# A change to a kernel

A Trainium2 kernel in raw Bass. Each change is traced through the code before it is run; then its result is given, and at the end why.

## The kernel

This version passes the check below.

~~~python
from contextlib import ExitStack
import concourse.bass as bass
from concourse import mybir
F32 = mybir.dt.float32
BF16 = mybir.dt.bfloat16
I16 = mybir.dt.int16
I32 = mybir.dt.int32
ALU = mybir.AluOpType
ACT = mybir.ActivationFunctionType
P = 128
D = 128
TABLE_ROWS = [1000, 1250, 12500, 1250, 125000, 1250, 12500, 1000, 1000, 1250, 1000, 12500, 1250,
              12500, 1000, 1250, 12500, 1000, 1000, 1000, 12500, 1250, 1000, 1000, 1250, 1000]
SELECTED = [0, 7, 8, 10, 14]
FETCHED = [f for f in range(len(TABLE_ROWS)) if f not in SELECTED]
SLOTS = [0] + [1 + f for f in SELECTED] + [1 + f for f in FETCHED]
F = len(SLOTS)
K_MAX = (F - 1) // 2
PAIRS = F * (F - 1) // 2
ZC = 3
ZK = PAIRS // ZC
SUB = 32
QUADS = P // SUB
ROWS = 1000
CHUNKS = 8
CR = ROWS // CHUNKS
PARTS = 3
NS = len(SELECTED)
NF = len(FETCHED)
S0 = 1 + NS
GROUP = 4
GROUPS = [(s, min(s + GROUP, F)) for s in range(S0, F, GROUP)]
NG = len(GROUPS)
TURNS = NG + 1
GRAMS = 4
GB = SUB // GRAMS
def pair_rows():
    first = {}
    n = D
    for a in range(F):
        for b in range(a + 1, F):
            first[a, b] = n
            n += 1
    rows = []
    for k in range(1, K_MAX + 1):
        for f in range(F):
            a, b = SLOTS[f], SLOTS[(f + k) % F]
            rows.append(first[min(a, b), max(a, b)])
    return rows
def tower(nc, dense_t, ids_fetched, ids_selected, tables, w1_pairs, w1_dense, w2, w3, b1, b2, out):
    B = dense_t.shape[1]
    H1 = w1_dense.shape[2]
    H2 = w2.shape[1]
    C1, C2 = H1 // P, H2 // P
    N = 2 * P
    NP = B // N
    MLPS = C1 + C2 + 1
    assert C1 == GRAMS and MLPS == 2 * GRAMS - 1 and NS <= GRAMS + 1
    with ExitStack() as ctx:
        def sb(name, shape, dt):
            return ctx.enter_context(nc.sbuf_tensor(name, shape, dt))
        def psum(name, shape):
            return ctx.enter_context(nc.psum_tensor(name, shape, F32))
        def sem(name):
            return ctx.enter_context(nc.semaphore(name))
        ident = sb("ident", [P, P], F32)
        row_i = sb("row_i", [CR, CHUNKS], I32)
        row_id = sb("row_id", [CR, CHUNKS], F32)
        w1z = sb("w1z", [ZK, ZC, H1], F32)
        w1ab = sb("w1ab", [P, 2, H1], F32)
        w1d = sb("w1d", [P, H1], F32)
        w2s = sb("w2s", [P, C1, H2], F32)
        w3s = sb("w3s", [P, C2], F32)
        b1s = sb("b1s", [P, C1], F32)
        b2s = sb("b2s", [P, C2], F32)
        rest = sb("rest", [CR, NS, CHUNKS * D], F32)
        parts = sb("parts", [CR, NS, PARTS, CHUNKS * D], BF16)
        idx = sb("idx", [P, 2, NF], I32)
        rows = sb("rows", [P, 2, NF, D], F32)
        ids_b = sb("ids_b", [CR, NS, N], I32)
        ids_s = sb("ids_s", [CR, NS, N], I16)
        onehot = sb("onehot", [CR, NS, CHUNKS, N], BF16)
        staged = sb("staged", [P, S0, N], F32)
        feat = sb("feat", [P, 2, P, SUB], F32)
        gram = sb("gram", [P, 2, F, SUB], F32)
        z = sb("z", [P, 2, F + K_MAX, SUB], F32)
        pairs = sb("pairs", [P, 2, K_MAX, F], F32)
        zt = sb("zt", [P, ZC + 1, N], F32)
        h1 = sb("h1", [P, C1, N], F32)
        h2 = sb("h2", [P, C2, N], F32)
        y = sb("y", [1, B], F32)
        turn_ps = psum("turn_ps", [P, 2, 512])
        gram_ps = psum("gram_ps", [P, 2, GB * P])
        pick_ps = psum("pick_ps", [P, 512])[:, 0:N]
        mlp_ps = psum("mlp_ps", [P, 512])[:, 0:N]
        ids_in = [sem(f"ids_in{u}") for u in range(2)]
        rows_in = [[sem(f"rows_in{u}_{g}") for g in range(NG)] for u in range(2)]
        ids_b_in = sem("ids_b_in")
        staged_in = sem("staged_in")
        zt_in = sem("zt_in")
        table_in = [sem(f"table_in{o}") for o in range(NS)]
        w1z_in = sem("w1z_in")
        w1ab_in = sem("w1ab_in")
        mlp_in = sem("mlp_in")
        y_out = sem("y_out")
        pool_passed = sem("pool_passed")
        sp_passed = sem("sp_passed")
        ident_zero = sem("ident_zero")
        ident_done = sem("ident_done")
        row_i_done = sem("row_i_done")
        row_id_done = sem("row_id_done")
        feat_zero = sem("feat_zero")
        w1d_done = sem("w1d_done")
        act_part = sem("act_part")
        dve_rest = sem("dve_rest")
        turned = sem("turned")
        turn_taken = sem("turn_taken")
        staged_taken = sem("staged_taken")
        ids_s_done = sem("ids_s_done")
        onehot_done = sem("onehot_done")
        picked = sem("picked")
        pick_taken = sem("pick_taken")
        grammed = sem("grammed")
        gram_taken = sem("gram_taken")
        z_done = sem("z_done")
        pairs_done = sem("pairs_done")
        layer = sem("layer")
        layer_taken = sem("layer_taken")
        rows_free = TURNS * 2
        block = ctx.enter_context(nc.Block())
        @block.sync
        def _(sp):
            def load_ids(i, u):
                sp.dma_start(idx[:, u, :], ids_fetched[bass.ds(i * N + u * P, P), :])\
                    .then_inc(ids_in[u], 16)
            def load_ids_b(i):
                sp.dma_start(ids_b[:, :, :], ids_selected[:, bass.ds(i * N, N)]
                             .rearrange("(a t) n -> a t n", a=1).to_broadcast([CR, NS, N]))\
                    .then_inc(ids_b_in, 16)
            def load_dense(i):
                sp.dma_start(staged[:, 0, :], dense_t[:, bass.ds(i * N, N)]).then_inc(staged_in, 16)
            def load_zt(i):
                sp.dma_start(zt[:, ZC, :], dense_t[:, bass.ds(i * N, N)]).then_inc(zt_in, 16)
            for u in range(2):
                load_ids(0, u)
            for o in range(NS):
                sp.dma_start(rest[:, o, :], tables[SELECTED[o]].rearrange("(r c) d -> r (c d)", c=CHUNKS))\
                    .then_inc(table_in[o], 16)
            load_ids_b(0)
            load_dense(0)
            load_zt(0)
            sp.dma_start(w1z[:, :, :], w1_pairs.rearrange("(c k) n -> k c n", c=ZC)).then_inc(w1z_in, 16)
            sp.dma_start(w1ab[:, :, :], w1_dense.rearrange("a k n -> k a n")).then_inc(w1ab_in, 16)
            sp.dma_start(w2s[:, :, :], w2.rearrange("(c k) n -> k c n", c=C1)).then_inc(mlp_in, 16)
            sp.dma_start(w3s[:, :], w3).then_inc(mlp_in, 16)
            sp.dma_start(b1s[:, :], b1).then_inc(mlp_in, 16)
            sp.dma_start(b2s[:, :], b2).then_inc(mlp_in, 16)
            sp.wait_ge(ids_s_done, 1)
            load_ids_b(1)
            def refill(i):
                for u in range(2):
                    sp.wait_ge(rows_in[u][NG - 1], (i + 1) * (16 * (GROUPS[-1][1] - GROUPS[-1][0])))
                    sp.sem_inc(sp_passed, 1)
                    load_ids(i + 1, u)
                    if u == 0:
                        sp.wait_ge(staged_taken, 2 * i + 2)
                        sp.sem_inc(sp_passed, 1)
                        load_dense(i + 1)
                sp.wait_ge(layer, i * MLPS + C1)
                sp.sem_inc(sp_passed, 1)
                load_zt(i + 1)
            with sp.Fori(0, NP - 2) as i:
                refill(i)
                sp.wait_ge(ids_s_done, i + 2)
                sp.sem_inc(sp_passed, 1)
                load_ids_b(i + 2)
            refill(NP - 2)
            sp.wait_ge(layer_taken, NP * MLPS + 1)
            sp.dma_start(out.rearrange("b a -> a b"), y[:, :]).then_inc(y_out, 16)
            sp.wait_ge(y_out, 16)
        @block.gpsimd
        def _(pool):
            pool.memset(ident[:, :], 0.0).then_inc(ident_zero, 1)
            pool.wait_ge(ident_zero, 1)
            pool.affine_select(out=ident[:, :], in_=ident[:, :], compare_op=ALU.not_equal, fill=1.0,
                               base=0, pattern=[[-1, P]], channel_multiplier=1).then_inc(ident_done, 1)
            pool.iota(row_i[:, :], pattern=[[1, CHUNKS]], base=0, channel_multiplier=CHUNKS)\
                .then_inc(row_i_done, 1)
            with pool.Fori(0, NP) as i:
                for u in range(2):
                    pool.wait_ge(ids_in[u], i * 16 + 16)
                    pool.sem_inc(pool_passed, 1)
                    for g, (a, b) in enumerate(GROUPS):
                        pool.wait_ge(turned, i * (2 * TURNS) + (u * TURNS + g + 1))
                        pool.sem_inc(pool_passed, 1)
                        for s in range(a, b):
                            n = s - S0
                            pool.indirect_dma_start(
                                rows[:, u, n, :], None, tables[FETCHED[n]],
                                bass.IndirectOffsetOnAxis(ap=idx[:, u, n:n + 1], axis=0))\
                                .then_inc(rows_in[u][g], 16)
        @block.tensor
        def _(pe):
            def turn_rows(i, u):
                for g, (a, b) in enumerate(GROUPS):
                    n = u * TURNS + g
                    pe.wait_ge(rows_in[u][g], i * (16 * (b - a)) + 16 * (b - a))
                    pe.wait_ge(turn_taken, i * (2 * TURNS) + n + 1)
                    for s in range(a, b):
                        t = pe.transpose(turn_ps[:, n % 2, (s - a) * P:(s - a + 1) * P],
                                         rows[:, u, s - S0, :], ident[:, :])
                    t.then_inc(turned, 1)
            def gram_blocks(i, u, c):
                if c == 0:
                    pe.wait_ge(turn_taken, i * (2 * TURNS) + (u * TURNS + NG + 2))
                pe.wait_ge(gram_taken, i * (2 * GRAMS) + (u * GRAMS + c + 1))
                for k in range(GB):
                    j = c * GB + k
                    m = pe.matmul(gram_ps[:, c % 2, k * P:k * P + QUADS * F]
                                  .rearrange("p (s g) -> p s g", s=QUADS),
                                  feat[:, u, j * QUADS:(j + 1) * QUADS, :].rearrange("d s f -> d (s f)"),
                                  feat[:, u, j * QUADS:(j + 1) * QUADS, 0:F],
                                  start=True, stop=True)
                m.then_inc(grammed, 1)
            def turn_pairs(i, u):
                n = u * TURNS + NG
                pe.wait_ge(pairs_done, i * 2 + u + 1)
                pe.wait_ge(turn_taken, i * (2 * TURNS) + n + 1)
                flat = pairs[:, u, :, :].rearrange("p k f -> p (k f)")
                for c in range(ZC):
                    t = pe.transpose(turn_ps[0:ZK, n % 2, c * P:(c + 1) * P],
                                     flat[:, c * ZK:(c + 1) * ZK], ident[:, :])
                t.then_inc(turned, 1)
            def pick(i, o):
                pe.wait_ge(onehot_done, i * NS + (o + 1))
                pe.wait_ge(pick_taken, i * NS + (o + 1))
                for c in range(CHUNKS):
                    for q in range(PARTS):
                        m = pe.matmul(pick_ps, parts[:, o, q, c * D:(c + 1) * D],
                                      onehot[:, o, c, :], start=(c == 0 and q == 0),
                                      stop=(c == CHUNKS - 1 and q == PARTS - 1))
                m.then_inc(picked, 1)
            def mlp(i, n):
                pe.wait_ge(layer_taken, i * MLPS + (n + 1))
                if n == 0:
                    pe.wait_ge(turn_taken, i * (2 * TURNS) + (2 * TURNS + 2))
                    pe.wait_ge(zt_in, i * 16 + 16)
                if n < C1:
                    for c in range(ZC):
                        pe.matmul(mlp_ps, w1z[:, c, n * P:(n + 1) * P], zt[0:ZK, c, :],
                                  start=(c == 0), stop=False)
                    h = pe.matmul(mlp_ps, w1d[:, n * P:(n + 1) * P], zt[:, ZC, :],
                                  start=False, stop=True)
                elif n < C1 + C2:
                    m = n - C1
                    for c in range(C1):
                        h = pe.matmul(mlp_ps, w2s[:, c, m * P:(m + 1) * P], h1[:, c, :],
                                      start=(c == 0), stop=(c == C1 - 1))
                else:
                    for c in range(C2):
                        h = pe.matmul(mlp_ps[0:1, :], w3s[:, c:c + 1], h2[:, c, :],
                                      start=(c == 0), stop=(c == C2 - 1))
                h.then_inc(layer, 1)
            pe.sem_inc(turned, rows_free)
            pe.wait_ge(ident_done, 1)
            for o in range(NS):
                pe.wait_ge(act_part, (PARTS - 1) * NS + o + 1)
                pick(0, o)
            pe.wait_ge(w1z_in, 16)
            pe.wait_ge(w1d_done, 1)
            pe.wait_ge(mlp_in, 64)
            def pair(i, first=False, last=False):
                turn_rows(i, 0)
                for c in range(GRAMS):
                    gram_blocks(i, 0, c)
                    if not first:
                        mlp(i - 1, c)
                if not last:
                    pick(i + 1, 0)
                turn_pairs(i, 0)
                turn_rows(i, 1)
                for c in range(GRAMS):
                    gram_blocks(i, 1, c)
                    if not first and c > 0:
                        mlp(i - 1, GRAMS + c - 1)
                    if not last and c + 1 < NS:
                        pick(i + 1, c + 1)
                turn_pairs(i, 1)
            pair(0, first=True)
            with pe.Fori(1, NP - 1) as i:
                pair(i)
            pair(NP - 1, last=True)
            for n in range(MLPS):
                mlp(NP - 1, n)
        @block.vector
        def _(dve):
            def make_onehot(i, first=False):
                dve.wait_ge(ids_b_in, i * 16 + 16)
                dve.tensor_copy(ids_s[:, :, :], ids_b[:, :, :]).then_inc(ids_s_done, 1)
                dve.wait_ge(ids_s_done, i + 1)
                for o in range(NS):
                    if not first:
                        dve.wait_ge(picked, (i - 1) * NS + (o + 1))
                    for c in range(CHUNKS):
                        t = dve.tensor_scalar(onehot[:, o, c, :], ids_s[:, o, :], row_id[:, c:c + 1],
                                              None, ALU.is_equal)
                    t.then_inc(onehot_done, 1)
            def place_staged(i, u):
                dve.wait_ge(pick_taken, i * NS + (NS + 1))
                dve.wait_ge(staged_in, i * 16 + 16)
                dve.tensor_copy(feat[:, u, :, 0:S0].rearrange("d p s -> d s p"),
                                staged[:, :, u * P:(u + 1) * P]).then_inc(staged_taken, 1)
            def place_rows(i, u):
                for g, (a, b) in enumerate(GROUPS):
                    n = u * TURNS + g
                    dve.wait_ge(turned, i * (2 * TURNS) + (rows_free + n + 1))
                    dve.tensor_copy(feat[:, u, :, a:b].rearrange("d p s -> d s p"),
                                    turn_ps[:, n % 2, 0:(b - a) * P].rearrange("d (s p) -> d s p", p=P))\
                        .then_inc(turn_taken, 1)
            def make_z(i, u):
                dve.wait_ge(gram_taken, i * (2 * GRAMS) + ((u + 1) * GRAMS + 2))
                dve.transpose(z[:, u, 0:F, :], gram[:, u, :, :])
                dve.transpose(z[:, u, F:F + K_MAX, :], gram[:, u, 0:K_MAX, :]).then_inc(z_done, 1)
                dve.wait_ge(z_done, i * 2 + (u + 3))
                flat = z[:, u, :, :].rearrange("p g f -> p (g f)")
                diagonals = bass.AP(flat.tensor, flat.offset + SUB,
                                    [list(flat.ap[0]), [SUB, K_MAX], [SUB + 1, F]])
                dve.tensor_copy(pairs[:, u, :, :], diagonals).then_inc(pairs_done, 1)
            def place_pairs(i, u):
                n = u * TURNS + NG
                dve.wait_ge(turned, i * (2 * TURNS) + (rows_free + n + 1))
                dve.tensor_copy(zt[0:ZK, 0:ZC, u * P:(u + 1) * P].rearrange("k c (j s) -> k c s j", s=QUADS),
                                turn_ps[0:ZK, n % 2, 0:ZC * P].rearrange("k (c s j) -> k c s j", c=ZC, s=QUADS))\
                    .then_inc(turn_taken, 1)
            dve.sem_inc(turn_taken, 2)
            dve.sem_inc(z_done, 2)
            for u in range(2):
                dve.memset(feat[:, u, :, F:SUB], 0.0).then_inc(feat_zero, 1)
            dve.wait_ge(row_i_done, 1)
            dve.tensor_copy(row_id[:, :], row_i[:, :]).then_inc(row_id_done, 1)
            dve.wait_ge(row_id_done, 1)
            make_onehot(0, first=True)
            for q in range(PARTS - 1):
                for o in range(NS):
                    dve.wait_ge(act_part, q * NS + o + 1)
                    dve.tensor_tensor(rest[:, o, :], rest[:, o, :], parts[:, o, q, :], ALU.subtract)\
                        .then_inc(dve_rest, 1)
            dve.wait_ge(w1ab_in, 16)
            dve.tensor_tensor(w1d[:, :], w1ab[:, 0, :], w1ab[:, 1, :], ALU.add).then_inc(w1d_done, 1)
            def pair(i, last):
                for u in range(2):
                    place_staged(i, u)
                place_rows(i, 0)
                if not last:
                    make_onehot(i + 1)
                make_z(i, 0)
                place_pairs(i, 0)
                place_rows(i, 1)
                make_z(i, 1)
                place_pairs(i, 1)
            with dve.Fori(0, NP - 1) as i:
                pair(i, False)
            pair(NP - 1, True)
        @block.scalar
        def _(act):
            def keep_grams(i, u, c):
                if c == 0:
                    act.wait_ge(z_done, i * 2 + (u + 1))
                act.wait_ge(grammed, i * (2 * GRAMS) + (u * GRAMS + c + 1))
                blocks = gram_ps[:, c % 2, :].rearrange("p (j x) -> p j x", j=GB)
                for s in range(QUADS):
                    q = slice(s * SUB, (s + 1) * SUB)
                    t = act.activation(gram[q, u, :, c * GB:(c + 1) * GB].rearrange("p g j -> p j g"),
                                       blocks[q, :, s * F:(s + 1) * F], ACT.Copy)
                t.then_inc(gram_taken, 1)
            def keep_pick(i, o):
                act.wait_ge(picked, i * NS + (o + 1))
                act.activation(staged[:, 1 + o, :], pick_ps, ACT.Copy).then_inc(pick_taken, 1)
            def keep_mlp(i, n):
                act.wait_ge(layer, i * MLPS + (n + 1))
                if n < C1:
                    t = act.activation(h1[:, n, :], mlp_ps, ACT.Relu, bias=b1s[:, n:n + 1])
                elif n < C1 + C2:
                    m = n - C1
                    t = act.activation(h2[:, m, :], mlp_ps, ACT.Relu, bias=b2s[:, m:m + 1])
                else:
                    t = act.activation(y[:, bass.ds(i * N, N)], mlp_ps[0:1, :], ACT.Copy)
                t.then_inc(layer_taken, 1)
            act.sem_inc(gram_taken, 2)
            act.sem_inc(pick_taken, 1)
            act.sem_inc(layer_taken, 1)
            for q in range(PARTS):
                for o in range(NS):
                    if q == 0:
                        act.wait_ge(table_in[o], 16)
                    else:
                        act.wait_ge(dve_rest, (q - 1) * NS + o + 1)
                    act.activation(parts[:, o, q, :], rest[:, o, :], ACT.Copy).then_inc(act_part, 1)
            act.wait_ge(mlp_in, 64)
            for o in range(NS):
                keep_pick(0, o)
            def pair(i, first=False, last=False):
                for c in range(GRAMS):
                    keep_grams(i, 0, c)
                    if not first:
                        keep_mlp(i - 1, c)
                if not last:
                    act.wait_ge(staged_taken, i * 2 + 2)
                    keep_pick(i + 1, 0)
                for c in range(GRAMS):
                    keep_grams(i, 1, c)
                    if not first and c > 0:
                        keep_mlp(i - 1, GRAMS + c - 1)
                    if not last and c + 1 < NS:
                        keep_pick(i + 1, c + 1)
            pair(0, first=True)
            with act.Fori(1, NP - 1) as i:
                pair(i)
            pair(NP - 1, last=True)
            for n in range(MLPS):
                keep_mlp(NP - 1, n)
def kernel(**inputs):
    import numpy as np
    import concourse.bacc as bacc
    from concourse.bass_utils import run_bass_kernel_spmd as run
    a = {k: np.asarray(v) for k, v in inputs.items()}
    ids, w1 = a["ids"], a["W_top1"]
    arrays = {
        "dense_t": a["r_dense_output"].T,
        "ids_fetched": ids[:, FETCHED],
        "ids_selected": ids[:, SELECTED].T,
        "w1_pairs": w1[pair_rows()],
        "w1_dense": np.stack([w1[:D], w1[D + PAIRS:]]),
        "w2": a["W_top2"],
        "w3": a["W_top3"].reshape(-1, P).T,
        "b1": a["b_top1"].reshape(-1, P).T,
        "b2": a["b_top2"].reshape(-1, P).T,
    }
    arrays |= {f"tbl_{f}": a[f"tbl_{f}"] for f in range(len(TABLE_ROWS))}
    arrays = {k: np.ascontiguousarray(v) for k, v in arrays.items()}
    nc = bacc.Bacc("TRN2", target_bir_lowering=False, num_devices=1)
    ap = {k: nc.dram_tensor(k, v.shape, mybir.dt.from_np(v.dtype), kind="ExternalInput").ap()
          for k, v in arrays.items()}
    out = nc.dram_tensor("y_out_dram", (ids.shape[0], 1), F32, kind="ExternalOutput").ap()
    tower(nc, ap["dense_t"], ap["ids_fetched"], ap["ids_selected"],
          [ap[f"tbl_{f}"] for f in range(len(TABLE_ROWS))], ap["w1_pairs"], ap["w1_dense"],
          ap["w2"], ap["w3"], ap["b1"], ap["b2"], out)
    return run(nc, [arrays], core_ids=[0]).results[0]["y_out_dram"]
~~~

## The check

Each version is built for the chip and then run in the instruction-level simulator with its race detector on. The run must end, and the outputs must be finite and agree with the reference within bounds. A version can fail by a data race, a semaphore race, a deadlock, NaN or inf, wrong values, a read of memory that it has not written, or a refusal by the build. The simulator fills memory that was never written with NaN and refuses most reads of bytes that still belong to an earlier tile.

## Change 1, to the kernel above

~~~diff
--- before.py
+++ after.py
@@ -31,8 +31,12 @@
 GROUP = 4
 GROUPS = [(s, min(s + GROUP, F)) for s in range(S0, F, GROUP)]
 NG = len(GROUPS)
+GRAMS = 4
 TURNS = NG + 1
-GRAMS = 4
+def group_turn(t, g):
+    return t * TURNS + (g if g < GRAMS else g + 1)
+def pairs_turn(t, last=False):
+    return (t + 1) * TURNS + (0 if last else GRAMS)
 GB = SUB // GRAMS
 def pair_rows():
     first = {}
@@ -47,6 +51,8 @@
             a, b = SLOTS[f], SLOTS[(f + k) % F]
             rows.append(first[min(a, b), max(a, b)])
     return rows
+def part_order():
+    return [(q, k - q) for k in range(NS + PARTS - 1) for q in range(PARTS) if 0 <= k - q < NS]
 def tower(nc, dense_t, ids_fetched, ids_selected, tables, w1_pairs, w1_dense, w2, w3, b1, b2, out):
     B = dense_t.shape[1]
     H1 = w1_dense.shape[2]
@@ -157,24 +163,36 @@
             sp.dma_start(b2s[:, :], b2).then_inc(mlp_in, 16)
             sp.wait_ge(ids_s_done, 1)
             load_ids_b(1)
-            def refill(i):
-                for u in range(2):
-                    sp.wait_ge(rows_in[u][NG - 1], (i + 1) * (16 * (GROUPS[-1][1] - GROUPS[-1][0])))
-                    sp.sem_inc(sp_passed, 1)
-                    load_ids(i + 1, u)
-                    if u == 0:
-                        sp.wait_ge(staged_taken, 2 * i + 2)
-                        sp.sem_inc(sp_passed, 1)
-                        load_dense(i + 1)
-                sp.wait_ge(layer, i * MLPS + C1)
+            last_group = 16 * (GROUPS[-1][1] - GROUPS[-1][0])
+            def next_ids(i, u):
+                sp.wait_ge(rows_in[u][NG - 1], i * last_group + last_group)
                 sp.sem_inc(sp_passed, 1)
-                load_zt(i + 1)
-            with sp.Fori(0, NP - 2) as i:
-                refill(i)
+                load_ids(i + 1, u)
+            def next_dense(i):
+                sp.wait_ge(staged_taken, i * 2 + 2)
+                sp.sem_inc(sp_passed, 1)
+                load_dense(i + 1)
+            def next_ids_b(i):
                 sp.wait_ge(ids_s_done, i + 2)
                 sp.sem_inc(sp_passed, 1)
                 load_ids_b(i + 2)
-            refill(NP - 2)
+            def pair(i):
+                next_ids(i, 0)
+                next_dense(i)
+                next_ids(i, 1)
+                sp.wait_ge(layer, i * MLPS - (MLPS - C1))
+                sp.sem_inc(sp_passed, 1)
+                load_zt(i)
+            next_ids(0, 0)
+            next_dense(0)
+            next_ids(0, 1)
+            next_ids_b(0)
+            with sp.Fori(1, NP - 2) as i:
+                pair(i)
+                next_ids_b(i)
+            pair(NP - 2)
+            sp.wait_ge(layer, (NP - 2) * MLPS + C1)
+            load_zt(NP - 1)
             sp.wait_ge(layer_taken, NP * MLPS + 1)
             sp.dma_start(out.rearrange("b a -> a b"), y[:, :]).then_inc(y_out, 16)
             sp.wait_ge(y_out, 16)
@@ -191,7 +209,7 @@
                     pool.wait_ge(ids_in[u], i * 16 + 16)
                     pool.sem_inc(pool_passed, 1)
                     for g, (a, b) in enumerate(GROUPS):
-                        pool.wait_ge(turned, i * (2 * TURNS) + (u * TURNS + g + 1))
+                        pool.wait_ge(turned, i * (2 * TURNS) + (u * TURNS + g + 2))
                         pool.sem_inc(pool_passed, 1)
                         for s in range(a, b):
                             n = s - S0
@@ -201,18 +219,19 @@
                                 .then_inc(rows_in[u][g], 16)
         @block.tensor
         def _(pe):
-            def turn_rows(i, u):
-                for g, (a, b) in enumerate(GROUPS):
-                    n = u * TURNS + g
-                    pe.wait_ge(rows_in[u][g], i * (16 * (b - a)) + 16 * (b - a))
-                    pe.wait_ge(turn_taken, i * (2 * TURNS) + n + 1)
-                    for s in range(a, b):
-                        t = pe.transpose(turn_ps[:, n % 2, (s - a) * P:(s - a + 1) * P],
-                                         rows[:, u, s - S0, :], ident[:, :])
-                    t.then_inc(turned, 1)
+            def turn_rows(i, u, g, n=None):
+                a, b = GROUPS[g]
+                n = group_turn(u, g) if n is None else n
+                pe.wait_ge(rows_in[u][g], i * (16 * (b - a)) + 16 * (b - a))
+                pe.wait_ge(turn_taken, i * (2 * TURNS) + (n + 1))
+                for s in range(a, b):
+                    t = pe.transpose(turn_ps[:, n % 2, (s - a) * P:(s - a + 1) * P],
+                                     rows[:, u, s - S0, :], ident[:, :])
+                t.then_inc(turned, 1)
             def gram_blocks(i, u, c):
                 if c == 0:
-                    pe.wait_ge(turn_taken, i * (2 * TURNS) + (u * TURNS + NG + 2))
+                    pe.wait_ge(turn_taken, i * (2 * TURNS) + (group_turn(u, NG - 1) + 3))
+                    pe.wait_ge(staged_taken, i * 2 + (u + 1))
                 pe.wait_ge(gram_taken, i * (2 * GRAMS) + (u * GRAMS + c + 1))
                 for k in range(GB):
                     j = c * GB + k
@@ -222,8 +241,8 @@
                                   feat[:, u, j * QUADS:(j + 1) * QUADS, 0:F],
                                   start=True, stop=True)
                 m.then_inc(grammed, 1)
-            def turn_pairs(i, u):
-                n = u * TURNS + NG
+            def turn_pairs(i, u, last=False):
+                n = pairs_turn(u, last)
                 pe.wait_ge(pairs_done, i * 2 + u + 1)
                 pe.wait_ge(turn_taken, i * (2 * TURNS) + n + 1)
                 flat = pairs[:, u, :, :].rearrange("p k f -> p (k f)")
@@ -240,10 +259,10 @@
                                       onehot[:, o, c, :], start=(c == 0 and q == 0),
                                       stop=(c == CHUNKS - 1 and q == PARTS - 1))
                 m.then_inc(picked, 1)
-            def mlp(i, n):
+            def mlp(i, n, last=False):
                 pe.wait_ge(layer_taken, i * MLPS + (n + 1))
                 if n == 0:
-                    pe.wait_ge(turn_taken, i * (2 * TURNS) + (2 * TURNS + 2))
+                    pe.wait_ge(turn_taken, i * (2 * TURNS) + (pairs_turn(1, last) + 3))
                     pe.wait_ge(zt_in, i * 16 + 16)
                 if n < C1:
                     for c in range(ZC):
@@ -261,62 +280,72 @@
                         h = pe.matmul(mlp_ps[0:1, :], w3s[:, c:c + 1], h2[:, c, :],
                                       start=(c == 0), stop=(c == C2 - 1))
                 h.then_inc(layer, 1)
-            pe.sem_inc(turned, rows_free)
+            pe.sem_inc(turned, rows_free + 1)
             pe.wait_ge(ident_done, 1)
-            for o in range(NS):
-                pe.wait_ge(act_part, (PARTS - 1) * NS + o + 1)
-                pick(0, o)
+            order = part_order()
+            for k in range(max(NS, NG)):
+                if k < NG:
+                    turn_rows(0, 0, k, n=k + 1)
+                if k < NS:
+                    pe.wait_ge(act_part, order.index((PARTS - 1, k)) + 1)
+                    pick(0, k)
             pe.wait_ge(w1z_in, 16)
             pe.wait_ge(w1d_done, 1)
             pe.wait_ge(mlp_in, 64)
             def pair(i, first=False, last=False):
-                turn_rows(i, 0)
                 for c in range(GRAMS):
                     gram_blocks(i, 0, c)
                     if not first:
                         mlp(i - 1, c)
+                    turn_rows(i, 1, c)
                 if not last:
                     pick(i + 1, 0)
                 turn_pairs(i, 0)
-                turn_rows(i, 1)
+                for g in range(GRAMS, NG):
+                    turn_rows(i, 1, g)
                 for c in range(GRAMS):
                     gram_blocks(i, 1, c)
+                    if not last and c + 1 < NS:
+                        pick(i + 1, c + 1)
                     if not first and c > 0:
                         mlp(i - 1, GRAMS + c - 1)
-                    if not last and c + 1 < NS:
-                        pick(i + 1, c + 1)
-                turn_pairs(i, 1)
+                    if not last:
+                        turn_rows(i + 1, 0, c)
+                turn_pairs(i, 1, last)
+                if not last:
+                    for g in range(GRAMS, NG):
+                        turn_rows(i + 1, 0, g)
             pair(0, first=True)
             with pe.Fori(1, NP - 1) as i:
                 pair(i)
             pair(NP - 1, last=True)
             for n in range(MLPS):
-                mlp(NP - 1, n)
+                mlp(NP - 1, n, last=True)
         @block.vector
         def _(dve):
-            def make_onehot(i, first=False):
+            def convert_ids(i):
                 dve.wait_ge(ids_b_in, i * 16 + 16)
                 dve.tensor_copy(ids_s[:, :, :], ids_b[:, :, :]).then_inc(ids_s_done, 1)
+            def make_onehot(i, o, first=False):
                 dve.wait_ge(ids_s_done, i + 1)
-                for o in range(NS):
-                    if not first:
-                        dve.wait_ge(picked, (i - 1) * NS + (o + 1))
-                    for c in range(CHUNKS):
-                        t = dve.tensor_scalar(onehot[:, o, c, :], ids_s[:, o, :], row_id[:, c:c + 1],
-                                              None, ALU.is_equal)
-                    t.then_inc(onehot_done, 1)
+                if not first:
+                    dve.wait_ge(picked, i * NS - (NS - o - 1))
+                for c in range(CHUNKS):
+                    t = dve.tensor_scalar(onehot[:, o, c, :], ids_s[:, o, :], row_id[:, c:c + 1],
+                                          None, ALU.is_equal)
+                t.then_inc(onehot_done, 1)
             def place_staged(i, u):
                 dve.wait_ge(pick_taken, i * NS + (NS + 1))
                 dve.wait_ge(staged_in, i * 16 + 16)
                 dve.tensor_copy(feat[:, u, :, 0:S0].rearrange("d p s -> d s p"),
                                 staged[:, :, u * P:(u + 1) * P]).then_inc(staged_taken, 1)
-            def place_rows(i, u):
-                for g, (a, b) in enumerate(GROUPS):
-                    n = u * TURNS + g
-                    dve.wait_ge(turned, i * (2 * TURNS) + (rows_free + n + 1))
-                    dve.tensor_copy(feat[:, u, :, a:b].rearrange("d p s -> d s p"),
-                                    turn_ps[:, n % 2, 0:(b - a) * P].rearrange("d (s p) -> d s p", p=P))\
-                        .then_inc(turn_taken, 1)
+            def place_rows(i, u, g, n=None):
+                a, b = GROUPS[g]
+                n = group_turn(u, g) if n is None else n
+                dve.wait_ge(turned, i * (2 * TURNS) + (rows_free + n + 1))
+                dve.tensor_copy(feat[:, u, :, a:b].rearrange("d p s -> d s p"),
+                                turn_ps[:, n % 2, 0:(b - a) * P].rearrange("d (s p) -> d s p", p=P))\
+                    .then_inc(turn_taken, 1)
             def make_z(i, u):
                 dve.wait_ge(gram_taken, i * (2 * GRAMS) + ((u + 1) * GRAMS + 2))
                 dve.transpose(z[:, u, 0:F, :], gram[:, u, :, :])
@@ -326,41 +355,58 @@
                 diagonals = bass.AP(flat.tensor, flat.offset + SUB,
                                     [list(flat.ap[0]), [SUB, K_MAX], [SUB + 1, F]])
                 dve.tensor_copy(pairs[:, u, :, :], diagonals).then_inc(pairs_done, 1)
-            def place_pairs(i, u):
-                n = u * TURNS + NG
+            def place_pairs(i, u, last=False):
+                n = pairs_turn(u, last)
                 dve.wait_ge(turned, i * (2 * TURNS) + (rows_free + n + 1))
                 dve.tensor_copy(zt[0:ZK, 0:ZC, u * P:(u + 1) * P].rearrange("k c (j s) -> k c s j", s=QUADS),
                                 turn_ps[0:ZK, n % 2, 0:ZC * P].rearrange("k (c s j) -> k c s j", c=ZC, s=QUADS))\
                     .then_inc(turn_taken, 1)
-            dve.sem_inc(turn_taken, 2)
+            dve.sem_inc(turn_taken, 3)
             dve.sem_inc(z_done, 2)
             for u in range(2):
                 dve.memset(feat[:, u, :, F:SUB], 0.0).then_inc(feat_zero, 1)
             dve.wait_ge(row_i_done, 1)
             dve.tensor_copy(row_id[:, :], row_i[:, :]).then_inc(row_id_done, 1)
             dve.wait_ge(row_id_done, 1)
-            make_onehot(0, first=True)
-            for q in range(PARTS - 1):
-                for o in range(NS):
-                    dve.wait_ge(act_part, q * NS + o + 1)
+            convert_ids(0)
+            for n, (q, o) in enumerate(part_order()):
+                if q == 0:
+                    make_onehot(0, o, first=True)
+                if q < PARTS - 1:
+                    dve.wait_ge(act_part, n + 1)
                     dve.tensor_tensor(rest[:, o, :], rest[:, o, :], parts[:, o, q, :], ALU.subtract)\
                         .then_inc(dve_rest, 1)
+            for g in range(NG):
+                place_rows(0, 0, g, n=g + 1)
+            place_staged(0, 0)
             dve.wait_ge(w1ab_in, 16)
             dve.tensor_tensor(w1d[:, :], w1ab[:, 0, :], w1ab[:, 1, :], ALU.add).then_inc(w1d_done, 1)
-            def pair(i, last):
-                for u in range(2):
-                    place_staged(i, u)
-                place_rows(i, 0)
-                if not last:
-                    make_onehot(i + 1)
+            def pair(i, last=False):
+                place_staged(i, 1)
+                if not last:
+                    convert_ids(i + 1)
+                for c in range(GRAMS):
+                    place_rows(i, 1, c)
+                    if not last and c < NS:
+                        make_onehot(i + 1, c)
                 make_z(i, 0)
                 place_pairs(i, 0)
-                place_rows(i, 1)
+                for g in range(GRAMS, NG):
+                    place_rows(i, 1, g)
+                if not last:
+                    for o in range(GRAMS, NS):
+                        make_onehot(i + 1, o)
+                    for c in range(GRAMS):
+                        place_rows(i + 1, 0, c)
                 make_z(i, 1)
-                place_pairs(i, 1)
+                place_pairs(i, 1, last)
+                if not last:
+                    for g in range(GRAMS, NG):
+                        place_rows(i + 1, 0, g)
+                    place_staged(i + 1, 0)
             with dve.Fori(0, NP - 1) as i:
-                pair(i, False)
-            pair(NP - 1, True)
+                pair(i)
+            pair(NP - 1, last=True)
         @block.scalar
         def _(act):
             def keep_grams(i, u, c):
@@ -389,13 +435,14 @@
             act.sem_inc(gram_taken, 2)
             act.sem_inc(pick_taken, 1)
             act.sem_inc(layer_taken, 1)
-            for q in range(PARTS):
-                for o in range(NS):
-                    if q == 0:
-                        act.wait_ge(table_in[o], 16)
-                    else:
-                        act.wait_ge(dve_rest, (q - 1) * NS + o + 1)
-                    act.activation(parts[:, o, q, :], rest[:, o, :], ACT.Copy).then_inc(act_part, 1)
+            order = part_order()
+            taken_off = [x for x in order if x[0] < PARTS - 1]
+            for q, o in order:
+                if q == 0:
+                    act.wait_ge(table_in[o], 16)
+                else:
+                    act.wait_ge(dve_rest, taken_off.index((q - 1, o)) + 1)
+                act.activation(parts[:, o, q, :], rest[:, o, :], ACT.Copy).then_inc(act_part, 1)
             act.wait_ge(mlp_in, 64)
             for o in range(NS):
                 keep_pick(0, o)
@@ -409,10 +456,10 @@
                     keep_pick(i + 1, 0)
                 for c in range(GRAMS):
                     keep_grams(i, 1, c)
+                    if not last and c + 1 < NS:
+                        keep_pick(i + 1, c + 1)
                     if not first and c > 0:
                         keep_mlp(i - 1, GRAMS + c - 1)
-                    if not last and c + 1 < NS:
-                        keep_pick(i + 1, c + 1)
             pair(0, first=True)
             with act.Fori(1, NP - 1) as i:
                 pair(i)
~~~

### Trace

1. Hunks in order.
 - Constants: adds `group_turn`, `pairs_turn`, `part_order`.
 - SP: `refill` is split into `next_ids` and `next_dense`, the loop's `load_ids_b` becomes `next_ids_b`, and `load_zt(i)` moves one pair later (`rows_in`, `staged_taken`, `layer`, `ids_s_done`).
 - Pool: the `turned` threshold goes from g+1 to g+2.
 - PE: `turn_rows` takes one group, `gram_blocks` gains a `staged_taken` wait, turns are renumbered, `turned` is seeded with 15, and rows of pair i+1 are turned inside pair i (`turn_ps` banks, `rows`).
 - DVE: one-hots are split, rows and staged are placed ahead, `turn_taken` is seeded with 3, and subtractions are reordered (`feat`, `ids_s`, `onehot`, `rest`).
 - ACT: parts follow `part_order`, and `keep_pick` precedes `keep_mlp`.

2. Numbers. F=27, NS=5, NF=21, S0=6, and GROUPS has five groups of 4 and one of 1, so NG=6, TURNS=7, GRAMS=4, rows_free=14. PSUM is unchanged: 2+4+1+1 = 8 banks.

3. Do PE and DVE number the turns alike?
 - The PE prologue uses n=1..6.
 - Pair 0 uses `group_turn(1,0..3)`=7..10, `pairs_turn(0)`=11, then 12, 13. Next come `group_turn(0,0..3)` of pair 1, which are 14..17, `pairs_turn(1)`=18, then 19, 20. Pair 1 starts at 21.
 - The last pair ends 12, 13, `pairs_turn(1,True)`=14.
 - DVE places 1..6, then 7..10, 11, 12, 13, 14..17, 18, 19, 20, in that same order.
 
 The sequences coincide without a gap. The base 14i is even, so `n % 2` alternates banks throughout.

4. `turned` starts at 15 and is 15+N after turn N. DVE waits for 14i+14+n+1 = 15+N, which is exact. `turn_taken` starts at 3 and is 3+N after N is taken. PE waits for N+1, so turn N-2, the previous owner of the bank, has been read. For N=1 and 2 the waits are 2 and 3, both met by the seed. For N=3 the wait is 4, after turn 1 is taken. PE writing one bank while DVE reads it is therefore excluded. The last turn 14 waits for 15 = 3+12, which is right too.

5. Can the pool overwrite `rows` early? It waits for `turned` ≥ 14i+7u+g+2.
 - i=0: at most 14, under the seed 15.
 - i=1, u=0, g=0: 16 means turn 1, the exact reader. g=5: 21 means turn 6.
 - i=1, u=1, g=0: 23 means turn 8, while the reader is 7. g=3: 26 means turn 11, reader 10. g=4: 27 means 12, exact.
 - i=2, u=0, g=0: 30 means 15, reader 14. g=4: 34 means 19, exact.
 
 No wait is too small. The larger ones name turns of earlier pairs, whose gathers the pool has already issued, so the surplus makes no cycle.

6. `gram_blocks` reads `feat`. For u=0 it waits for `turn_taken` at 6+3=9, turn 6, and for `staged_taken` ≥ 2i+1. For u=1 it waits for 13+3=16 and 2i+2. `staged_taken` counts (0,0), (0,1), (1,0), and so on, so these are the proper copies. The zero columns precede them in the DVE stream.

7. Is `feat` overwritten before the grams have read it? `place_rows(i + 1, 0, c)` and `place_staged(i + 1, 0)` follow `make_z(i, 0)`, whose wait for `gram_taken` ≥ 8i+6 covers all four grams of u=0. `place_staged(i, 1)` and `place_rows(i, 1, c)` follow `make_z(i - 1, 1)`, which waited for 8(i-1)+10. Both halves are protected.

8. The MLP input. `mlp(i,0)` waits for `turn_taken` 14i+18+3, so turn 18 has been placed; for the last pair it is 14+3=17. `place_pairs(i,0)` overwrites `zt` only after `turn_pairs(i,0)`, which PE issues behind `mlp(i-1,0..3)`. The Trainium skill's TensorE page says that matmuls complete in program order, so the increment covers those reads. `load_zt(i)` waits for `layer` ≥ 7i-3 = 7(i-1)+4. That is 4 for i=1, and the tail uses 7(NP-2)+4 for NP-1. The sequence is complete.

9. Prologue parts. The order is (0,0); (0,1),(1,0); (0,2),(1,1),(2,0); (0,3),(1,2),(2,1); (0,4),(1,3),(2,2); (1,4),(2,3); (2,4).
 - DVE subtracts the ten with q<2 in the order of `taken_off`, each waiting for `act_part` n+1.
 - ACT for (1,0) waits for `dve_rest` 1, for (1,1) 2, for (2,0) 3, and for (2,4) 10. Each is produced by an earlier step, so no cycle.
 - A same-engine read-after-write on `rest` needs a semaphore, by the VectorE page. The subtraction (1,o) waits for ACT's (1,o), which waited for `dve_rest` of (0,o), and that supplies it.
 - `pick(0,k)` waits for the index of (2,k), which follows (0,k) and (1,k).

10. Does the prologue block? PE: turn 1, pick 0, turn 2, pick 1, then turn 3 needs DVE's first placement. DVE reaches it after the part work, which needs only ACT, DMA and the pool's `row_i`. Pick 1 needs `keep_pick(0,0)`, after ACT's parts and `mlp_in`, and neither depends on PE. `place_staged(0,0)` needs `pick_taken` 6; the five keeps have no wait on staging. `w1d_done` comes after that, while PE waits for it only after all picks and turns. It proceeds.

11. One-hots. `make_onehot(i+1,o)` waits for `picked` ≥ 5(i+1)-(4-o) = 5i+o+1, i.e. pick(i,o) done, so the overwrite is ordered. Its input waits for `ids_s_done` ≥ i+2. PE's pick(i+1,0) needs one-hot 0, made after turn 7, which PE issued before. Pick(i+1,4), in the second half, needs one-hot 4, made after turns 12 and 13, both issued before `gram_blocks(i,1,0)`.

12. Middle trip for a cycle. In the second half turn 16 needs 14 taken; DVE takes 14..17 before `make_z(i,1)`, which needs gram (i,1,3). PE reaches it having waited at most for 14 taken. ACT's order gram, pick, mlp equals PE's in the second half, and gram, mlp, then pick in the first. `keep_pick(i+1,0)` needs `staged_taken` 2i+2, the first DVE act of the pair. This order holds together.

13. SP order in pair i: rows(i,0,5) are gathered from ids loaded in pair i-1, `staged_taken` 2i+2 comes early, rows(i,1,5) likewise, and `layer` 7(i-1)+4 falls in PE's first half. Then `ids_s_done` i+2 comes from `convert_ids(i+1)`, whose data were loaded one trip before. Pair i+1's rows need only `next_ids(i,0)`, the first item. Loads reach `ids_b(NP-1)` through i=NP-3. `next_ids_b(0)` supposes NP ≥ 3; B is not printed.

14. Semaphore races: `ids_in`, `staged_in`, `zt_in` and `ids_b_in` each get their next DMA only after a signal from behind the consumer's wait. `rows_in[u][g]` increments again only after the turn that waited for it; SP's own wait on the last group precedes `load_ids`. The single in-order incrementers of `turned` and `turn_taken` leave no alternative increment.

15. Weighing. No fault was found. The riskiest new access is `place_rows(i + 1, 0, c)` into `feat[:, 0]` inside pair i, closed by `dve.wait_ge(gram_taken, i * (2 * GRAMS) + ((u + 1) * GRAMS + 2))` in `make_z(i, 0)`. What remains is the unprinted batch size and the detector's view of the SP and pool loops. The forecast is a pass.

Verdict before the run: it passes the check (chance of passing: 89 in 100).

### Result

The version passed the check.

## Why change 1 passed

A near version deadlocked:

~~~text
DeadlockException: Deadlock detected!
simulate(): machine quiescent with 19 timeline(s) still parked — deadlock:
  core 0 I-1404: parked on SemWait { wait: SyncWait { sync_type: semaphore, id: 137, ant_name: Some("turn_taken"), wait_mode: sem_ge_imm, wait_value: Some(117), wait_reg: None }, receive_overhead_ns: 29 }
  core 0 I-157: parked on SemWait { wait: SyncWait { sync_type: semaphore, id: 148, ant_name: Some("layer_taken"), wait_mode: sem_ge_imm, wait_value: Some(57), wait_reg: None }, receive_overhead_ns: 0 }
[cut]
~~~

From that version to this one:

~~~diff
--- before.py
+++ after.py
@@ -36,6 +36,6 @@
 def group_turn(t, g):
     return t * TURNS + (g if g < GRAMS else g + 1)
-def pairs_turn(t):
-    return (t + 1) * TURNS + GRAMS
+def pairs_turn(t, last=False):
+    return (t + 1) * TURNS + (0 if last else GRAMS)
 GB = SUB // GRAMS
 def pair_rows():
@@ -242,6 +242,6 @@
                                   start=True, stop=True)
                 m.then_inc(grammed, 1)
-            def turn_pairs(i, u):
-                n = pairs_turn(u)
+            def turn_pairs(i, u, last=False):
+                n = pairs_turn(u, last)
                 pe.wait_ge(pairs_done, i * 2 + u + 1)
                 pe.wait_ge(turn_taken, i * (2 * TURNS) + n + 1)
@@ -260,8 +260,8 @@
                                       stop=(c == CHUNKS - 1 and q == PARTS - 1))
                 m.then_inc(picked, 1)
-            def mlp(i, n):
+            def mlp(i, n, last=False):
                 pe.wait_ge(layer_taken, i * MLPS + (n + 1))
                 if n == 0:
-                    pe.wait_ge(turn_taken, i * (2 * TURNS) + (pairs_turn(1) + 3))
+                    pe.wait_ge(turn_taken, i * (2 * TURNS) + (pairs_turn(1, last) + 3))
                     pe.wait_ge(zt_in, i * 16 + 16)
                 if n < C1:
@@ -312,5 +312,5 @@
                     if not last:
                         turn_rows(i + 1, 0, c)
-                turn_pairs(i, 1)
+                turn_pairs(i, 1, last)
                 if not last:
                     for g in range(GRAMS, NG):
@@ -321,5 +321,5 @@
             pair(NP - 1, last=True)
             for n in range(MLPS):
-                mlp(NP - 1, n)
+                mlp(NP - 1, n, last=True)
         @block.vector
         def _(dve):
@@ -356,6 +356,6 @@
                                     [list(flat.ap[0]), [SUB, K_MAX], [SUB + 1, F]])
                 dve.tensor_copy(pairs[:, u, :, :], diagonals).then_inc(pairs_done, 1)
-            def place_pairs(i, u):
-                n = pairs_turn(u)
+            def place_pairs(i, u, last=False):
+                n = pairs_turn(u, last)
                 dve.wait_ge(turned, i * (2 * TURNS) + (rows_free + n + 1))
                 dve.tensor_copy(zt[0:ZK, 0:ZC, u * P:(u + 1) * P].rearrange("k c (j s) -> k c s j", s=QUADS),
@@ -400,5 +400,5 @@
                         place_rows(i + 1, 0, c)
                 make_z(i, 1)
-                place_pairs(i, 1)
+                place_pairs(i, 1, last)
                 if not last:
                     for g in range(GRAMS, NG):
~~~

The easiest place to break is the turn count at the tail. A normal pair turns its second set of pairs at `pairs_turn(1)` = 18, because turns 14 to 17 belong to the next pair's rows (19 and 20, also rows of the next pair, follow it). The last pair has no such rows, so its final turn must follow 13 directly. `(0 if last else GRAMS)` makes it 14.

The near version kept 18. Its PE wait in `turn_pairs` is 14i + 19, and 117 gives i = 7, hence NP = 8. By then the placed turns run to 98 + 13 = 111, so `turn_taken` is 3 + 111 = 114 and can never reach 117. This version waits for 98 + 15 = 113. Its `mlp` wait is 98 + 17 = 115, which is met once turn 112 has been placed. The old one, 119, was also out of reach, as was DVE's `turned` ≥ 131 against 126; the printed part of the message shows neither.

The `layer_taken` wait for 57 = 8·7 + 1 is SP's wait before the output DMA, a consequence. The rule comes from the code: a wait value must not exceed the seed plus the increments that can really be issued before it. The message confirms it. No chip run is shown.

The trace in hindsight. The forecast was right. Step 3 decided it by listing PE's turn sequence to the end, where the last pair runs 12, 13, 14 "without a gap"; step 4 and step 8 add the matching waits, 15 and 17.

Step 13 has one false clause: "Pair i+1's rows need only `next_ids(i,0)`". That holds for the u=0 rows turned inside pair i; the u=1 rows need `next_ids(i, 1)`, the third item in SP's `pair`. The conclusion stands, since those rows are turned only in pair i+1.

The doubt about NP ≥ 3 is settled: the near message gives NP = 8. The simulator pass also settles the detector's view of the loops, for the simulator only.

To carry over. When work of the next iteration is pulled into the current one and turns are counted by one semaphore, recount the last iteration, where that work is absent, on the producer, the consumer and every later wait.
